# A change to a kernel

A Trainium2 kernel in raw Bass for eight cores. Each change is traced through the code before it is run; then its result is given, and at the end why.

## The inputs

From the reference program:

~~~python
kernel_name = 'mk_adj_resnorm_d2_adj_r2_e01957'
_drawn_inputs = setup_inputs
def setup_inputs(seed: int=0):
    np.random.seed(seed)
    _w = jnp.asarray
    def _rec_inputs():
        import jax
        import jax.numpy as jnp
        _gk = jax.random.key(seed)
        x = -0.0002928 + 1 * jax.random.normal(jax.random.fold_in(_gk, 1), (2048, 512), jnp.float32)
        _a = jax.random.bernoulli(jax.random.fold_in(_gk, 2), 0.000976562, (2048, 2048))
        _a = jnp.logical_or(_a, jnp.swapaxes(_a, -1, -2))
        _a = jnp.logical_or(_a, jnp.eye(2048, dtype=bool))
        _af = _a.astype(jnp.float32)
        adj = _af
        return (x, adj)
    x, adj = _rec_inputs()
    def _L0_gnn_setup():
        import jax, jax.numpy as jnp
        import numpy as np
        N = 2048
        D_IN = 512
        H = 16
        DH = D_IN // H
        ALPHA = 0.2
        MASK_VAL = -65500.0
        key = jax.random.key(seed)
        ks = jax.random.split(key, 7)
        x = jax.random.normal(ks[0], (N, D_IN), dtype=jnp.float32)
        adj = jax.random.randint(ks[1], (N, N), 0, 2).astype(jnp.float32)
        s = 1.0 / np.sqrt(D_IN)
        W_seq = jax.random.normal(ks[2], (D_IN, D_IN), dtype=jnp.float32) * s
        a1 = jax.random.normal(ks[3], (DH,), dtype=jnp.float32) / np.sqrt(DH)
        a2 = jax.random.normal(ks[4], (DH,), dtype=jnp.float32) / np.sqrt(DH)
        W_out = jax.random.normal(ks[5], (D_IN, D_IN), dtype=jnp.float32) * s
        b_out = jax.random.normal(ks[6], (D_IN,), dtype=jnp.float32) * 0.01
        return {'x': x, 'adj': adj, 'W_seq': W_seq, 'a1': a1, 'a2': a2, 'W_out': W_out, 'b_out': b_out}
    _L0_gnn_all = _L0_gnn_setup()
    _L0_gnn_in = {k: v for k, v in _L0_gnn_all.items() if k in ('W_seq', 'a1', 'a2', 'W_out', 'b_out')}
    del _L0_gnn_all
    def _L1_gnn_setup():
        import jax, jax.numpy as jnp
        import numpy as np
        N = 4096
        IN_FEATURES = 512
        OUT_FEATURES = 512
        key = jax.random.key(seed)
        k_x, k_adj, k_w, k_b = jax.random.split(key, 4)
        x = jax.random.normal(k_x, (N, IN_FEATURES), dtype=jnp.float32)
        adj = jax.random.uniform(k_adj, (N, N), dtype=jnp.float32)
        stdv = 1.0 / np.sqrt(OUT_FEATURES)
        weight = jax.random.uniform(k_w, (IN_FEATURES, OUT_FEATURES), dtype=jnp.float32, minval=-stdv, maxval=stdv)
        bias = jax.random.uniform(k_b, (OUT_FEATURES,), dtype=jnp.float32, minval=-stdv, maxval=stdv)
        return {'x': x, 'adj': adj, 'weight': weight, 'bias': bias}
    _L1_gnn_all = _L1_gnn_setup()
    _L1_gnn_in = {k: v for k, v in _L1_gnn_all.items() if k in ('weight', 'bias')}
    del _L1_gnn_all
    return {'x': x, 'adj': adj, 'L0_gnn_W_seq': _L0_gnn_in['W_seq'], 'L0_gnn_a1': _L0_gnn_in['a1'], 'L0_gnn_a2': _L0_gnn_in['a2'], 'L0_gnn_W_out': _L0_gnn_in['W_out'], 'L0_gnn_b_out': _L0_gnn_in['b_out'], 'L1_gnn_weight': _L1_gnn_in['weight'], 'L1_gnn_bias': _L1_gnn_in['bias']}
def setup_inputs(seed=0):
    import zlib
    import numpy as np
    out = dict(_drawn_inputs(seed))
    spreads = {}
    factors = {'L0_gnn_b_out': 3.896, 'L1_gnn_bias': 3.878}
    for name, (base, spread) in spreads.items():
        noise = np.random.default_rng([zlib.crc32(name.encode()), seed]).standard_normal(out[name].shape)
        drawn = base * np.exp(spread * noise) if base else spread * noise
        out[name] = jnp.asarray(drawn.astype(out[name].dtype))
    for name, factor in factors.items():
        out[name] = (out[name] * factor).astype(out[name].dtype)
    return out
~~~

## The kernel

This version passes the check below. Parts that the changes do not touch are left out, as marked.

~~~python
import numpy as np
import concourse.bass as bass
from concourse import mybir
from contextlib import ExitStack
P = 128
N = 2048
D = 512
H = 16
DH = D // H
T = N // P
KC = D // P
CORES = 8
OWN = N // CORES
OT = OWN // P
# ... lines 15 to 17 left out
RT = NR // P
# ... lines 19 to 25 left out
BATCHES = [(2, 4), (4, 6), (6, 8)]
# ... lines 27 to 33 left out
FIRST_MIXED = 3
# ... lines 35 to 40 left out
TABLE = D + 2 * H
BLOCK = 4
STAGED = 8
AUX = D + OWN
GROUPS = [(0, 4), (4, 8), (8, 12), (12, 14), (14, 15), (15, 16)]
PROJECTIONS = 4
HALVED = (0, 1, 2)
ROWS = 5
LONG_ROW = RT % ROWS
CB = BLOCK * P
NB = N // CB
# ... lines 52 to 60 left out
STEEP = 2.0 ** 40
# ... lines 62 to 69 left out
fp32, fp16 = mybir.dt.float32, mybir.dt.float16
fp8, u8, u32, i32 = mybir.dt.float8e4, mybir.dt.uint8, mybir.dt.uint32, mybir.dt.int32
# ... lines 72 to 78 left out
        self.nc, self.ctx, self.stage, self.sems, self.again = nc, ctx, stage, io["sems"], io["again"]
    def sb(self, name, shape, dt):
        return self.ctx.enter_context(self.nc.sbuf_tensor(name, shape, dt))
    def pb(self, name, shape, dt):
        return self.ctx.enter_context(self.nc.psum_tensor(name, shape, dt))
    def sem(self, name):
        if (self.stage, name) not in self.sems:
            taken = self.again.pop() if self.again else self.nc.alloc_semaphore(f"{self.stage}_{name}")
            self.sems[self.stage, name] = taken
        return self.sems[self.stage, name]
# ... lines 89 to 97 left out
        self.bias = r.sb("bias", [P, 2, D], fp32)
        self.x1 = r.sb("x1_own", [P, OT, D], fp32)
        self.g16 = [r.sb(f"edge_sums_{w}", [P, KC, OWN], fp16) for w in ("h", "l")]
class Lists:
    def __init__(self, nc, ctx, io):
# ... lines 103 to 107 left out
        self.first = r.sb("first", [P, SETS], fp32)
        self.end = r.sb("end", [P, SETS], fp32)
# ... lines 110 to 114 left out
        self.before = r.sb("before", [P, P], fp16)
# ... lines 116 to 120 left out
        self.verdict = r.sb("verdict", [P, 3 + SETS], fp32)
        self.ones_row = r.sb("ones_row", [1, P], fp32)
        self.ones16 = r.sb("ones16", [P, P], fp16)
        self.long_row = r.sb("long_row", [P, RT, P], fp16)
        self.row_scores = r.sb("row_scores", [P, SETS, 2, H], fp32)
# ... lines 126 to 131 stand in the diff
        features, held = KC * 2 * CB, BUFFERS * W * TABLE
        room = r.sb("room", [P, max(held, features + ROWS * ROW + N)], fp32)
        self.nodes = room[:, 0:held].rearrange("p (u k c) -> p u k c", u=BUFFERS, k=W)
        self.features = room[:, 0:features]
        self.from_own = room[:, held:held + RT * OWN // 2].bitcast(fp16).rearrange("p (t n) -> p t n", t=RT)
        xs = self.features.rearrange("p (u k n) -> p u k n", k=KC, u=2)
        self.xs = [xs[:, 0], xs[:, 1], xs[:, 0], self.xr[:, OT:OT + KC]]
        edges = room[:, features:features + ROWS * ROW].rearrange("p (u n) -> p u n", n=ROW)
# ... lines 140 to 144 left out
        self.pad_rows = edges[:, ROWS - 1, 0:TABLE]
        self.node = room[:, features + ROWS * ROW:features + ROWS * ROW + N]
def prepare(nc, kept, lists, io):
    with ExitStack() as ctx:
        r = Room(nc, ctx, "prepare", io)
        sb, pb, sem = r.sb, r.pb, r.sem
# ... lines 151 to 153 left out
        wf = sb("wf", [P, KC, D], fp32)
# ... lines 155 to 163 left out
        w2f = (own16.rearrange("p t n -> p (t n)").bitcast(fp32).rearrange("p (k n) -> p k n", k=KC), wf[:])
# ... lines 165 to 171 stand in the diff
            return late_staged[:, first - STAGED:end - STAGED] if first < T - 1 else last_staged
        ranks = lists.places[:, 0:P]
# ... lines 174 to 181 left out
        before = lists.before
        one_each = sb("one_each", [P, OTHER], fp32)
        flag = sb("flag", [P, OTHER], fp32)
        flag16 = sb("flag16", [P, OTHER + 1], fp16)
# ... lines 186 to 192 stand in the diff
        pad_row = sb("pad_row", [P, RT], fp32)
# ... lines 194 to 210 left out
        long_far = sb("long_far", [P, RT], fp32)
        long_rank = sb("long_rank", [P, RT], fp32)
        long_picks = sb("long_picks", [P, RT, P], fp16)
        long_data = sb("long_data", [P, RT, 2], fp16)
        psq = [pb(f"psq{u}", [P, D], fp32) for u in range(PROJECTIONS)]
# ... lines 216 to 222 stand in the diff
        counts = small[:, 0:OTHER + 1]
        listed_at = small[:, 16:16 + 2 * (RT - OT)].rearrange("p (q c) -> p q c", c=2)
        seen = small[:, 32:32 + OTHER]
        long_counts = small[:, 64:64 + RT + 1]
# ... lines 227 to 229 left out
        x_loaded = [sem(f"x_loaded{b}") for b in range(NB)]
# ... lines 231 to 237 stand in the diff
        w_high = sem("w_high")
        w_split = sem("w_split")
        multiplied = sem("multiplied")
        wa_step = sem("wa_step")
# ... lines 242 to 244 left out
        w2_split = sem("w2_split")
        x_high = sem("x_high")
        x_split = sem("x_split")
        projected = sem("projected")
        tile_staged = sem("tile_staged")
        scored = sem("scored")
        tile_scored = sem("tile_scored")
        table_in = sem("table_in")
        seen_counted = sem("seen_counted")
        flag_step = sem("flag_step")
        counted = sem("counted")
        rank_step = sem("rank_step")
# ... lines 257 to 260 left out
        idx_ready = sem("idx_ready")
        degreed = sem("degreed")
        searched = sem("searched")
        long_step = sem("long_step")
        long_counted = sem("long_counted")
        long_picked = sem("long_picked")
# ... lines 267 to 278 left out
        def splits(blocks):
            return blocks + len([b for b in HALVED if b < blocks])
        block = ctx.enter_context(nc.Block())
        @block.sync
        def _(sp):
            def load_x(b):
                if b == 2:
                    sp.wait_ge(x_split, splits(1))
# ... lines 287 to 290 left out
            sp.dma_start(wf[:], split_rows("w_seq")).then_inc(w_loaded, 16)
# ... lines 292 to 296 left out
            load_x(3)
# ... lines 298 to 319 stand in the diff
            for m in (before, ids, kept.idf, kept.idb, lists.ones16, lists.ones_row, one_each):
# ... lines 321 to 326 left out
            for at, value in ((lists.pad_rows[:, 0:H], 0.0), (lists.pad_rows[:, H:2 * H], NONE),
# ... lines 328 to 350 left out
            for at, count in ((most[:, 0:OT], CHUNKS[0]), (most[:, OT:RT - 1], W), (most[:, RT - 1:RT], CHUNKS[RT - 1])):
                nc.gpsimd.memset(at, float(count * P)).then_inc(consts_ready, 1)
# ... lines 353 to 367 left out
            def fetch_edges(t):
                if t >= ROWS:
                    pool.wait_ge(degreed, t - ROWS + 1)
                    pool.wait_ge(searched, t - ROWS + 1)
                if t == ROWS - 1:
                    pool.wait_ge(pad_in, 16)
                nc.gpsimd.indirect_dma_start(rows[t % ROWS], None, io["adj"],
                                             bass.IndirectOffsetOnAxis(ap=idx[:, t:t + 1], axis=0)
                                             ).then_inc(edges_in[t % ROWS], 16)
# ... lines 377 to 389 stand in the diff
            nc.gpsimd.indirect_dma_start(rows[LONG_ROW], None, io["adj"],
                                         bass.IndirectOffsetOnAxis(ap=idx[:, LONG:LONG + 1], axis=0)
                                         ).then_inc(lists.long_edges_in, 16)
        @block.scalar
        def _(act):
            def x_cut(b):
                act.wait_ge(x_loaded[b], 16)
                if b >= 2:
                    act.wait_ge(projected, BLOCK * (b - 1))
                    act.wait_ge(scored, BLOCK * (b - 1))
                for c in np.split(np.arange(CB), 2 if b in HALVED else 1):
                    at = slice(c[0], c[-1] + 1)
                    nc.scalar.activation(xp[0][:, :, b % 2, at], xs[b][:, :, at], ACT.Copy).then_inc(x_high, 1)
            def stage(t):
                act.wait_ge(projected, t + 1)
# ... lines 405 to 411 stand in the diff
                act.wait_ge(scored, t + 1)
                nc.scalar.activation(sc[:, t].rearrange("p s h -> p (s h)"), psc[t % 2][:], ACT.Copy, scale=1.0 / UP)
                nc.scalar.activation(staged(t, t + 1)[:, 0, 0:2 * H], psc[t % 2][:], ACT.Copy, scale=1.0 / UP
                                     ).then_inc(tile_scored, 1)
            def count(t):
                if t < OT:
                    act.wait_ge(own_edges_in[t], 16)
                else:
                    act.wait_ge(edges_in[t % ROWS], 16 * ((t - OT) // ROWS + 1))
                    act.wait_ge(wa_step, KC)
# ... lines 422 to 425 left out
            def w2_cut(m):
                act.wait_ge(w2_loaded[m], 16)
                nc.scalar.activation(kept.w16[m][0][:], w2f[m], ACT.Copy, scale=UP).then_inc(w2_high[m], 1)
# ... lines 429 to 431 left out
            for k in range(0, KC, 2):
                nc.scalar.activation(wp16[0][:, k:k + 2, 0:D], wf[:, k:k + 2], ACT.Copy, scale=UP).then_inc(w_high, 1)
# ... lines 434 to 465 left out
        def _(dve):
# ... lines 467 to 513 left out
            def spread_rows(t):
                at = lists.spreads[:, BASE[t] * P:(BASE[t] + CHUNKS[t]) * P]
                dve.wait_ge(offset_step, 4)
                dve.wait_ge(listing, 1)
                dve.wait_ge(w2_split, 1)
                nc.vector.tensor_scalar(at, lists.places[:, 0:CHUNKS[t] * P], lists.end[:, t:t + 1], None,
                                        ALU.is_lt).then_inc(spread_step, 1)
                dve.wait_ge(spread_step, t + 1)
                nc.vector.scalar_tensor_tensor(at, lists.places[:, 0:CHUNKS[t] * P], lists.first[:, t:t + 1], at,
                                               ALU.is_ge, ALU.mult).then_inc(spread_made, 1)
# ... lines 524 to 559 left out
            for t in range(OTHER):
                nc.vector.tensor_scalar(picks[:, t, :], ranks, in_row[:, t:t + 1], None,
                                        ALU.is_equal).then_inc(picked, 1)
# ... lines 563 to 566 left out
            nc.vector.scalar_tensor_tensor(pad_row[:, OT:RT], listed_at[:, :, 1], 0.0, lists.elsewhere[:, OT:RT, 0],
                                           ALU.is_equal, ALU.mult).then_inc(idx_step, 1)
            nc.vector.scalar_tensor_tensor(pad[:, OT:RT], listed_at[:, :, 1], 0.0, empty_row[:, OT:RT],
                                           ALU.is_equal, ALU.mult).then_inc(idx_step, 1)
            dve.wait_ge(idx_step, 1)
            nc.vector.tensor_tensor(idx[:, OT:RT], listed_at[:, :, 0], pad_row[:, OT:RT], ALU.add).then_inc(idx_ready, 1)
# ... lines 573 to 577 left out
            nc.vector.tensor_tensor(idx_aux[:, OT:RT], listed_at[:, :, 0], pad[:, OT:RT], ALU.add).then_inc(idx_ready, 1)
# ... lines 579 to 581 left out
            dve.wait_ge(wa_step, KC)
# ... lines 583 to 590 left out
            search(4)
            search(5)
# ... lines 593 to 600 stand in the diff
                                    ALU.add).then_inc(long_step, 1)
            dve.wait_ge(degreed, RT)
            nc.vector.scalar_tensor_tensor(is_long[:], degree[:], float(K), listed[:], ALU.is_gt,
                                           ALU.mult).then_inc(long_step, 1)
            dve.wait_ge(long_step, 2)
            nc.vector.tensor_copy(long16[:, 0:RT], is_long[:]).then_inc(long_step, 1)
# ... lines 607 to 612 stand in the diff
                                           ALU.is_equal, ALU.mult).then_inc(list_step, 1)
            dve.wait_ge(list_step, 1)
            nc.vector.tensor_tensor(chosen[:], spread(lists.one_to_eight[:][:, None, :], [P, 2 * CHUNKS[0], K]),
                                    spread(behind[:][:, :, None], [P, 2 * CHUNKS[0], K]), ALU.is_equal).then_inc(list_step, 1)
            dve.wait_ge(list_step, 3)
            nc.vector.tensor_tensor(chosen[:], chosen[:], own_list[:, :, 0:K], ALU.mult).then_inc(list_step, 1)
            dve.wait_ge(list_step, 4)
            nc.vector.tensor_reduce(column[:], chosen[:], AX.X, ALU.add).then_inc(list_step, 1)
# ... lines 621 to 634 stand in the diff
            nc.vector.scalar_tensor_tensor(long_pad[:], lists.long_last[:], float(N), lists.elsewhere[:, 0, 0:1],
                                           ALU.is_equal, ALU.mult).then_inc(unused, 1)
# ... lines 637 to 640 left out
            nc.vector.tensor_scalar(lists.idx_s1[:, LONG:LONG + 1], long_pad[:], float(TABLE // H), None, ALU.mult)
# ... lines 642 to 644 left out
        def _(pe):
            def x_tile(x, k, t):
                return xp[x][:, k, t // BLOCK % 2, t % BLOCK * P:(t % BLOCK + 1) * P]
            def project(t):
                b = t // BLOCK
                pe.wait_ge(x_split, splits(b) + 1 if b in HALVED and t % BLOCK < BLOCK // 2 else splits(b + 1))
                if t >= PROJECTIONS:
                    pe.wait_ge(tile_staged, t - PROJECTIONS + 1)
# ... lines 653 to 665 left out
            def count_long():
                pe.wait_ge(long_step, 5)
                nc.tensor.matmul(long_counts, before[:], long16[:], start=True, stop=False)
                nc.tensor.matmul(long_counts, lists.ones16[:], long_sofar[:], start=False, stop=True).then_inc(long_counted, 1)
# ... lines 670 to 682 left out
            def list_long():
                pe.wait_ge(long_picked, RT)
                for t in range(RT):
# ... lines 686 to 691 stand in the diff
            pe.wait_ge(w_split, KC // 2)
# ... lines 693 to 696 left out
            for j in range(OTHER):
                for t in range(OT):
                    last = nc.tensor.matmul(seen[:, j:j + 1], own16[:, t, OWN + j * P:OWN + (j + 1) * P],
# ... lines 700 to 713 left out
            for t in range(BLOCK + 1, AHEAD + 1):
                project(t)
            pe.wait_ge(wa_split, 1)
            for t in range(BLOCK):
                score(t)
            project(AHEAD + 1)
            for t in range(BLOCK, 2 * BLOCK):
                score(t)
# ... lines 722 to 733 stand in the diff
        r = Room(nc, ctx, "lists", io)
        sb, pb, sem = r.sb, r.pb, r.sem
        nodes, idx = lists.nodes, lists.idx
        wh, wl = kept.w16[0]
        found2 = sb("found2", [P, K], u32)
# ... lines 739 to 793 left out
        al_high = sem("al_high")
        long_masked = sem("long_masked")
        long_searched = sem("long_searched")
        long_found = sem("long_found")
        long_step = sem("long_step2")
# ... lines 799 to 850 left out
        x_split = sem("x_split")
# ... lines 852 to 857 stand in the diff
        own_z = sem("own_z")
# ... lines 859 to 863 left out
        written = sem("written")
# ... lines 865 to 877 left out
        def mixed_in(n):
            if n == FIRST_MIXED:
                return [t for t in range(RT) if ORDER.index(t) < n]
            return [t for t in range(RT) if ORDER.index(t) == n - 1 >= FIRST_MIXED]
# ... lines 882 to 884 left out
            return kept.x1[:, t, :] if t < OT else x1r[:, t % 2, :]
# ... lines 886 to 895 stand in the diff
                for k in range(edges_of(n)):
                    nc.gpsimd.indirect_dma_start(
                        nodes[:, n % BUFFERS, k, :], None, io["table"],
                        bass.IndirectOffsetOnAxis(ap=lists.edges[:, BASE[ORDER[n]] + k:BASE[ORDER[n]] + k + 1], axis=0)
                    ).then_inc(nodes_in[n % BUFFERS], 16)
            def fetch_scores(s):
                nc.gpsimd.indirect_dma_start(
                    lists.row_scores[:, s, 0, :], None, io["table"].rearrange("n (r h) -> (n r) h", h=H),
# ... lines 904 to 916 left out
            def weigh_last(n):
                pool.wait_ge(e_exp, n + 1)
                for k in range(by_dve(n), edges_of(n)):
                    v = nodes[:, n % BUFFERS, k, 2 * H:TABLE].rearrange("p (h d) -> p h d", h=H)
                    nc.gpsimd.tensor_tensor(v, v, spread(el[:, n % 2, k, :][:, :, None], [P, H, DH]),
                                            ALU.mult).then_inc(last_weighed, 1)
# ... lines 923 to 928 stand in the diff
                if n < SETS:
                    if n >= BUFFERS:
                        pool.wait_ge(set_summed, n - BUFFERS + 1)
# ... lines 932 to 937 stand in the diff
                    fetch(n)
                if n - 2 in HELPED:
                    weigh_last(n - 2)
                if n == SETS + 2:
                    pool.wait_ge(x_split, OT)
                    for t in range(OT):
                        nc.gpsimd.tensor_tensor(kept.x1[:, t], kept.x1[:, t], kept.bias[:, 1, :], ALU.add).then_inc(own_biased, 1)
# ... lines 945 to 950 left out
        def _(act):
# ... lines 952 to 956 left out
            def keep_rows(s):
                j, c = TURNS.index(s), CHUNKS[s]
                act.wait_ge(rows_turned, j + 1)
                nc.scalar.activation(edge_rows[:, BASE[s]:BASE[s] + c, :], turning[j % 2][:, 0:c, :], ACT.Copy).then_inc(rows_ready, 1)
            def x1_high(t):
# ... lines 962 to 965 left out
                nc.scalar.activation(xp[:, u, 0], z[:, u], ACT.Identity, bias=shift[:, u], scale=rs[:, u]).then_inc(x1_ready, 1)
                if t < RT - 1:
                    nc.scalar.activation(x1(t), z[:, u], ACT.Identity, bias=shift[:, u], scale=rs[:, u]).then_inc(x1_ready, 1)
            def high(t):
# ... lines 970 to 973 left out
                nc.scalar.activation(hp[:, u, 0], ht[:, u], ACT.Copy).then_inc(h_high, 1)
# ... lines 975 to 982 left out
            def turned(t):
# ... lines 984 to 986 left out
                nc.scalar.activation(h_t[:, t % 2].rearrange("p w k n -> p (w k n)"),
                                     ph[:].rearrange("p w k n -> p (w k n)"), ACT.Copy).then_inc(h_out, 1)
            keep_rows(0)
            keep_rows(1)
            keep_rows(2)
# ... lines 992 to 1002 stand in the diff
                early, late = ([], mixed_in(n)) if LATE_WEIGHTS < n < HELPED[0] else (mixed_in(n), [])
# ... lines 1004 to 1022 left out
            for u in range(2):
# ... lines 1024 to 1027 left out
                nc.scalar.activation(kept.g16[0][:, 2 * u:2 * u + 2], pg[u][:], ACT.Copy).then_inc(sums_high, 1)
        @block.vector
        def _(dve):
            def guards(first, end):
                base = 4 if first else 0
                if first:
                    dve.wait_ge(s1_in, 16 * (end - first))
# ... lines 1035 to 1046 left out
            def spread_rows(s):
                j = TURNS.index(s) - OT
                at = lists.spreads[:, BASE[s] * P:(BASE[s] + CHUNKS[s]) * P]
                nc.vector.tensor_scalar(at, lists.places[:, 0:CHUNKS[s] * P], lists.end[:, s:s + 1], None,
                                        ALU.is_lt).then_inc(spread_step, 1)
                dve.wait_ge(spread_step, j + 1)
                nc.vector.scalar_tensor_tensor(at, lists.places[:, 0:CHUNKS[s] * P], lists.first[:, s:s + 1], at,
                                               ALU.is_ge, ALU.mult).then_inc(spread_made, 1)
# ... lines 1055 to 1072 left out
            def list_batch(i):
                first, end = BATCHES[i]
# ... lines 1075 to 1116 left out
            def h_low(t):
                dve.wait_ge(h_high, t + 1)
# ... lines 1119 to 1124 stand in the diff
                u = t % 2
                dve.wait_ge(y_exp, t + 1)
                nc.vector.scalar_tensor_tensor(ye[:, u], y[:, u], 0.0, ye[:, u], ALU.max, ALU.add).then_inc(y_elu, 1)
            def add_x(t):
                u = t % 2
                dve.wait_ge(y_elu, t + 1)
                if t < OT:
                    dve.wait_ge(lists.aux_own_in, 16)
                else:
                    dve.wait_ge(lists.aux_listed_in, 16 * (RT - OT))
# ... lines 1135 to 1149 left out
            def x_low(t):
                dve.wait_ge(x1_ready, 2 * t + 2)
                nc.vector.tensor_tensor(xp[:, t % 2, 1], x1(t), xp[:, t % 2, 0], ALU.subtract).then_inc(x_split, 1)
            def find_long():
                dve.wait_ge(lists.long_edges_in, 16)
                nc.vector.scalar_tensor_tensor(lists.rest, lists.node, lists.long_last[:], lists.rows[LONG_ROW],
                                               ALU.is_gt, ALU.mult).then_inc(long_masked, 1)
# ... lines 1157 to 1288 left out
        def _(pe):
# ... lines 1290 to 1488 left out
        self.al = r.sb("al", [P, RT, OWN], fp16)
        self.sums = r.sb("edge_sums", [P, KC, OWN], fp32)
def clear(nc, sems):
    with nc.Block() as block:
        @block.sync
        def _(sp):
            for s in sems:
                sp.sem_clear(s)
def dense_values(nc, kept, ways, io):
    with ExitStack() as ctx:
        r = Room(nc, ctx, "dense_values", io)
        sb, pb, sem = r.sb, r.pb, r.sem
# ... lines 1501 to 1503 left out
        wf = sb("dwf", [P, KC, D], fp32)
# ... lines 1505 to 1509 left out
        psq = [pb(f"dpsq{u}", [P, D], fp32) for u in range(2)]
# ... lines 1511 to 1519 left out
        x_split = sem("x_split")
# ... lines 1521 to 1526 left out
        block = ctx.enter_context(nc.Block())
        @block.sync
        def _(sp):
            sp.dma_start(wf[:], io["w_seq"].rearrange("(k p) n -> p k n", p=P)).then_inc(w_loaded, 16)
            for k in range(KC):
                sp.dma_start(xs[:, k, :], io["x_t"][k * P:(k + 1) * P, :]).then_inc(x_loaded[k], 16)
            sp.wait_ge(scores_out, NB)
            sp.dma_start(io["s1_rows"], s1r[:]).then_inc(scores_in, 16)
            sp.wait_ge(scores_in, 16)
        @block.scalar
        def _(act):
            act.wait_ge(exp_in, 1)
            nc.scalar.activation(F[:, 0], tt[:], ACT.Exp).then_inc(exp_out, 1)
            nc.scalar.activation(F[:, 1], tt[:], ACT.Exp, scale=SLOPE).then_inc(exp_out, 1)
            act.wait_ge(w_loaded, 16)
            nc.scalar.activation(wp16[0][:], wf[:], ACT.Copy, scale=UP).then_inc(w_high, 1)
            for k in range(KC):
                act.wait_ge(x_loaded[k], 16)
                nc.scalar.activation(xp[0][:, k], xs[:, k], ACT.Copy).then_inc(x_high, 1)
            for t in range(T):
                act.wait_ge(scaled, 2 * t + 2)
                nc.scalar.activation(V[:, t, :, 0:CV], vt[:, t % 2].rearrange("p h a c -> p h (a c)"),
                                     ACT.Copy).then_inc(v_high, 1)
        @block.vector
        def _(dve):
# ... lines 1552 to 1582 left out
        def _(pe):
            for b in range(NB):
                for t in range(BLOCK):
                    last = nc.tensor.transpose(pst[b][:, t * P:(t + 1) * P], sc[:, BLOCK * b + t, 0, :], kept.idf[:])
                last.then_inc(scores_turned, 1)
            pe.wait_ge(w_split, 1)
            pe.wait_ge(x_split, KC)
            for t in range(T):
                if t >= 2:
                    pe.wait_ge(scaled, 2 * t - 2)
                for k in range(KC):
                    for m, (x, w) in enumerate(PARTS):
                        last = nc.tensor.matmul(psq[t % 2][:], xp[x][:, k, t * P:(t + 1) * P], wp16[w][:, k, :],
                                                start=(k == 0 and m == 0), stop=(k == KC - 1 and m == 2))
                last.then_inc(projected, 1)
def dense_rows(nc, kept, ways, io, half):
    with ExitStack() as ctx:
        r = Room(nc, ctx, "dense_rows", io)
        sb, pb, sem = r.sb, r.pb, r.sem
# ... lines 1602 to 1617 left out
        block = ctx.enter_context(nc.Block())
        @block.sync
        def _(sp):
            for a in range(2):
                sp.dma_start(ways.s1b[a][:], io["s1_rows"][a:a + 1, half * NR:(half + 1) * NR].to_broadcast([P, NR])
                             ).then_inc(heads_in, 16)
            sp.dma_start(alf[:], io["own_cols"][half * NR:(half + 1) * NR, :].rearrange("(t p) i -> p t i", p=P)
                         ).then_inc(al_in, 16)
            for t in range(RT):
                if t >= 2:
                    sp.wait_ge(edges_cast, t - 1)
                n = (half * RT + t) * P
                sp.dma_start(at[:, t % 2], io["adj"][n:n + P, :]).then_inc(edges_in[t % 2], 16)
            sp.wait_ge(heads_in, 32)
        @block.gpsimd
        def _(pool):
            pool.wait_ge(al_in, 16)
            nc.gpsimd.tensor_copy(ways.al[:], alf[:])
            for t in range(RT):
                pool.wait_ge(edges_in[t % 2], 16 * (t // 2) + 16)
                if t >= 2:
                    pool.wait_ge(edges_turned, 2 * (t - 1))
                nc.gpsimd.tensor_copy(ab[:, t % 2], at[:, t % 2]).then_inc(edges_cast, 1)
        @block.scalar
        def _(act):
            act.wait_ge(row_step, 4)
            nc.scalar.activation(ea[:], ea[:], ACT.Exp).then_inc(row_exp, 1)
            for t in range(RT):
                for f in range(2):
                    act.wait_ge(edges_turned, 2 * t + f + 1)
                    nc.scalar.activation(adjT[:, t, f * (T // 2):(f + 1) * (T // 2), :], pat[f][:], ACT.Copy,
                                         scale=float(FP8_ONE)).then_inc(edges_out, 1)
        @block.vector
        def _(dve):
            nc.vector.tensor_tensor(t1[:], kept.sc[:, half * RT:(half + 1) * RT, 0, :],
                                    spread(kept.G[:, None, H:2 * H], [P, RT, H]), ALU.add).then_inc(row_step, 1)
            dve.wait_ge(row_step, 1)
            nc.vector.scalar_tensor_tensor(lr[:], t1[:], SLOPE, t1[:], ALU.mult, ALU.max).then_inc(row_step, 1)
            dve.wait_ge(row_step, 2)
            nc.vector.tensor_tensor(ea[:, :, 0], t1[:], lr[:], ALU.subtract).then_inc(row_step, 1)
            nc.vector.scalar_tensor_tensor(ea[:, :, 1], t1[:], SLOPE, lr[:], ALU.mult, ALU.subtract).then_inc(row_step, 1)
            dve.wait_ge(row_exp, 1)
            nc.vector.tensor_copy(AB[:, :, 0], ea[:, :, 0])
            nc.vector.tensor_scalar(AB[:, :, 1], ea[:, :, 1], -1.0, None, ALU.mult)
        @block.tensor
        def _(pe):
            for t in range(RT):
                pe.wait_ge(edges_cast, t + 1)
                for f in range(2):
                    if t:
                        pe.wait_ge(edges_out, 2 * (t - 1) + f + 1)
                    for b in range(T // 2):
                        c = (f * (T // 2) + b) * P
                        last = nc.tensor.transpose(pat[f][:, b, :], ab[:, t % 2, c:c + P], kept.idb[:])
                    last.then_inc(edges_turned, 1)
def dense_way(nc, kept, io):
    sems, halves = io["sems"], ("dense_rows", "dense_attend", "dense_finish")
# ... lines 1675 to 1686 left out
def dense_attend(nc, ways, io, half):
    with ExitStack() as ctx:
        r = Room(nc, ctx, "dense_attend", io)
        sb, pb, sem = r.sb, r.pb, r.sem
# ... lines 1691 to 1723 left out
        block = ctx.enter_context(nc.Block())
        @block.sync
        def _(sp):
            for h in range(2, H):
                sp.wait_ge(masked, NCH * (h - 1))
                sp.dma_start(s1b[h % 2][:], io["s1_rows"][h:h + 1, half * NR:(half + 1) * NR].to_broadcast([P, NR])
                             ).then_inc(head_in[h % 2], 16)
        @block.scalar
        def _(act):
# ... lines 1733 to 1741 left out
            for h in range(H):
# ... lines 1743 to 1746 left out
                for c in range(NCH):
                    for j in range(CH * c + CH // 2, CH * (c + 1)):
                        ins = nc.scalar.activation(edge[a][:, j, :].bitcast(fp8), s1b[a][:], ACT.Sigmoid,
                                                   bias=S2[:, h, 1, j:j + 1], scale=STEEP, saturate=False)
# ... lines 1751 to 1755 left out
        def _(dve):
# ... lines 1757 to 1794 left out
        def _(pe):
# ... lines 1796 to 1821 left out
        def _(pool):
            def join_plain(it):
                pool.wait_ge(plain_out, 3 * it + 3)
                nc.gpsimd.tensor_tensor(plain[:], asum[:, :, 0:C], asum[:, :, C:CV], ALU.add).then_inc(plain_joined, 1)
                pool.wait_ge(plain_joined, it + 1)
                nc.gpsimd.tensor_tensor(plain[:], plain[:], spread(AB[:, it, 1, :][:, :, None], [P, H, C]),
                                        ALU.mult).then_inc(plain_step, 1)
                pool.wait_ge(plain_step, 2 * it + 1)
                nc.gpsimd.tensor_tensor(hid[:, it], hid[:, it], plain[:], ALU.subtract).then_inc(plain_step, 1)
                pool.wait_ge(plain_step, 2 * it + 2)
            nc.gpsimd.memset(hid[:], 0.0).then_inc(joined, 1)
            pool.wait_ge(joined, 1)
            for it in range(RT):
                if it:
                    join(pool, nc.gpsimd, 2 * it - 1)
                    join_plain(it - 1)
                join(pool, nc.gpsimd, 2 * it)
            join_plain(RT - 1)
def dense_finish(nc, kept, ways, io, half):
    with ExitStack() as ctx:
        r = Room(nc, ctx, "dense_finish", io)
        sb, pb, sem = r.sb, r.pb, r.sem
        hid, al, idb = ways.hid, ways.al, kept.idb
# ... lines 1845 to 1871 left out
        first = OT if half == 0 else 0
        def x1(t):
            return kept.x1[:, t, :] if t < first else x1r[:, t % 2, :]
        block = ctx.enter_context(nc.Block())
        @block.sync
        def _(sp):
            for t in range(RT):
                sp.dma_start(xr[:, t, :], io["x_rows"][(half * RT + t) * P:(half * RT + t + 1) * P, :]).then_inc(x_in[t], 16)
        @block.gpsimd
        def _(pool):
# ... lines 1882 to 1904 left out
        def _(act):
# ... lines 1906 to 1942 left out
        def _(dve):
# ... lines 1944 to 1989 left out
        def _(pe):
# ... lines 1991 to 2020 left out
def write_own(nc, kept, io):
    with ExitStack() as ctx:
        r = Room(nc, ctx, "write", io)
        sb, pb, sem = r.sb, r.pb, r.sem
# ... lines 2025 to 2034 left out
        consts_set, xb_ready, mixed, z_ready, stats_ready, var_ready, eps_added, rstd_ready, o_ready, \
            written = (sem(n + "_own") for n in (
                "consts_set", "xb_ready", "mixed", "z_ready", "stats_ready", "var_ready",
                "eps_added", "rstd_ready", "o_ready", "written"))
        block = ctx.enter_context(nc.Block())
        @block.sync
        def _(sp):
            for t in range(OT):
                sp.wait_ge(o_ready, t + 1)
                sp.dma_start(io["out"][t * P:(t + 1) * P, :], y[:, t]).then_inc(written, 16)
            sp.wait_ge(written, 16 * OT)
        @block.gpsimd
        def _(pool):
            nc.gpsimd.memset(consts[:, 0:1], EPS).then_inc(consts_set, 1)
            nc.gpsimd.memset(consts[:, 1:2], -0.5).then_inc(consts_set, 1)
            for t in range(OT):
                nc.gpsimd.tensor_tensor(xb[:, t], kept.x1[:, t], kept.bias[:, 1, :], ALU.add).then_inc(xb_ready, 1)
            pool.wait_ge(consts_set, 2)
            for t in range(OT):
                pool.wait_ge(var_ready, t + 1)
                nc.gpsimd.tensor_tensor(ve[:, t], mv[:, t, 1:2], consts[:, 0:1], ALU.add).then_inc(eps_added, 1)
                pool.wait_ge(eps_added, t + 1)
                nc.gpsimd.tensor_tensor(rs[:, t], ve[:, t], consts[:, 1:2], ALU.pow).then_inc(rstd_ready, 1)
        @block.vector
        def _(dve):
            for t in range(OT):
                dve.wait_ge(mixed, t + 1)
                dve.wait_ge(xb_ready, t + 1)
                nc.vector.scalar_tensor_tensor(z[:, t], po[t][:], 1.0 / UP, xb[:, t], ALU.mult, ALU.add).then_inc(z_ready, 1)
                dve.wait_ge(z_ready, t + 1)
                nc.vector.bn_stats(st[:, t], z[:, t]).then_inc(stats_ready, 1)
                dve.wait_ge(stats_ready, t + 1)
                nc.vector.bn_aggr(mv[:, t], st[:, t]).then_inc(var_ready, 1)
            for t in range(OT):
                dve.wait_ge(rstd_ready, t + 1)
                nc.vector.tensor_scalar(y[:, t], z[:, t], mv[:, t, 0:1], rs[:, t], ALU.subtract,
                                        ALU.mult).then_inc(o_ready, 1)
        @block.tensor
        def _(pe):
            for t in range(OT):
                for k in range(KC):
                    for m, (x, w) in enumerate(PARTS):
# ... lines 2077 to 2082 stand in the diff
    nc = bass.Bass("TRN2", target_bir_lowering=False)
    io = {name: nc.dram_tensor(name, shape, fp32, kind="ExternalInput").ap() for name, shape in INPUTS.items()}
    io["out"] = nc.dram_tensor("out", [OWN, D], fp32, kind="ExternalOutput").ap()
    io["table"] = nc.dram_tensor("table", [N + P, TABLE], fp32, kind="Internal").ap()
    io["s1_rows"] = nc.dram_tensor("s1_rows", [H, N], fp32, kind="Internal").ap()
    io["sems"], io["again"] = {}, []
    with ExitStack() as ctx:
        kept = Kept(nc, ctx, io)
        with ExitStack() as short:
            lists = Lists(nc, short, io)
            prepare(nc, kept, lists, io)
            attend_lists(nc, kept, lists, io)
# ... lines 2095 to 2104 stand in the diff
    x, adj = np.asarray(x), np.asarray(adj)
    biases = np.concatenate([np.asarray(L0_gnn_b_out), np.asarray(L1_gnn_bias)])
    shared = {"w_seq": L0_gnn_W_seq, "a12": np.concatenate([np.asarray(L0_gnn_a1), np.asarray(L0_gnn_a2)]),
              "w_out": L0_gnn_W_out, "w_gcn": L1_gnn_weight, "biases": np.tile(biases, (P, 1))}
    shared = {name: np.ascontiguousarray(np.asarray(a)) for name, a in shared.items()}
    in_maps = []
    for c in range(CORES):
# ... lines 2112 to 2114 left out
        aux = np.concatenate([np.concatenate([x_c, own_cols], axis=1), np.zeros((P, AUX), x.dtype)])
# ... lines 2116 to 2119 left out
~~~

## The check

Each version is built for the chip and then run in the instruction-level simulator with its race detector on. The run must end, and the outputs must be finite and agree with the reference within bounds. A version can fail by a data race, a semaphore race, a deadlock, NaN or inf, wrong values, a read of memory that it has not written, or a refusal by the build. The simulator fills memory that was never written with NaN and refuses most reads of bytes that still belong to an earlier tile.

## Change 1, to the kernel above

~~~diff
--- before.py
+++ after.py
@@ -126,6 +126,8 @@
         self.aux = r.sb("aux_rows", [P, RT, AUX], fp32)
         self.xr = self.aux[:, :, 0:D]
         self.al = self.aux[:, :, D:AUX]
+        self.idx_aux = r.sb("idx_aux", [P, RT], u32)
+        self.last_table_in = r.sem("last_table_in")
         self.aux_own_in = r.sem("aux_own_in")
         self.aux_listed_in = r.sem("aux_listed_in")
         self.long_edges_in = r.sem("long_edges_in")
@@ -165,7 +167,7 @@
         picks = lists.spreads[:, 0:OTHER * P].rearrange("p (t r) -> p t r", r=P)
         early_staged = sb("staged", [P, STAGED, TABLE], fp32)
         late_staged = lists.features[:, 0:(T - 1 - STAGED) * TABLE].rearrange("p (u c) -> p u c", c=TABLE)
-        last_staged = wf[:].rearrange("p k n -> p (k n)")[:, 0:TABLE].rearrange("p (u c) -> p u c", u=1)
+        last_staged = lists.pad_rows.rearrange("p (u c) -> p u c", u=1)
         def staged(first, end):
             if first < STAGED:
                 return early_staged[:, first:end]
@@ -186,7 +188,7 @@
         sofar = sb("sofar", [P, OTHER + 1], fp16)
         far = sb("far", [P, OTHER], fp32)
         rank = sb("rank", [P, OTHER], fp32)
-        idx_aux = sb("idx_aux", [P, RT], u32)
+        idx_aux = lists.idx_aux
         empty_row = lists.empty_row
         warm = sb("warm", [P, 2], fp32)
         pad = sb("pad", [P, RT], fp32)
@@ -216,7 +218,7 @@
         psc = [pb(f"psc{u}", [P, 2 * H], fp32) for u in range(2)]
         small = pb("small", [P, BANK], fp32)
         turns = pb("turns", [P, BANK], fp32)
-        plong = turns[:].bitcast(fp16).rearrange("p (t n) -> p t n", t=RT)
+        plong = psq[0][:].bitcast(fp16).rearrange("p (t n) -> p t n", t=RT)
         own_list = turns[:, 0:2 * CHUNKS[0] * COLUMNS].rearrange("p (c n) -> p c n", n=COLUMNS)
         own_sums = turns[:, BANK // 2:BANK // 2 + 2 * OT].rearrange("p (a t) -> p a t", a=2)
         other_sums = psc[0][:, 0:2 * (RT - OT)].rearrange("p (a t) -> p a t", a=2)
@@ -231,7 +233,6 @@
         own_edges_in = [sem(f"own_edges_in{t}") for t in range(OT)]
         edges_in = [sem(f"edges_in{u}") for u in range(ROWS)]
         w2_loaded = [sem(f"w2_loaded{m}") for m in range(2)]
-        bias_loaded = sem("bias_loaded")
         filled = sem("filled")
         warmed = sem("warmed")
         consts_ready = sem("consts_ready")
@@ -298,22 +299,18 @@
             sp.wait_ge(pad_filled, 3)
             sp.dma_start(io["table"][N:N + P, :], lists.pad_rows).then_inc(pad_in, 16)
             load_x(2)
-            sp.dma_start(kept.bias[:].rearrange("p m n -> p (m n)"), io["biases"]).then_inc(bias_loaded, 16)
             sp.wait_ge(seen_counted, 1)
             sp.dma_start(w2f[0], split_rows("w_out")).then_inc(w2_loaded[0], 16)
             sp.wait_ge(w_split, KC // 2)
             sp.wait_ge(multiplied, 2 * KC)
             sp.dma_start(w2f[1], split_rows("w_gcn")).then_inc(w2_loaded[1], 16)
-            sp.wait_ge(wa_step, KC)
-            sp.dma_start(lists.aux[:, 0:OT, :], io["aux"][0:OWN, :].rearrange("(t p) n -> p t n", p=P)
-                         ).then_inc(lists.aux_own_in, 16)
             table = io["table"].rearrange("(t p) c -> p t c", p=P)
             for first, end in GROUPS:
                 sp.wait_ge(tile_staged, end)
                 sp.wait_ge(tile_scored, end)
-                sp.dma_start(table[:, first:end, :], staged(first, end)).then_inc(table_in, 16)
-            sp.wait_ge(table_in, 16 * len(GROUPS))
-            sp.wait_ge(bias_loaded, 16)
+                sp.dma_start(table[:, first:end, :], staged(first, end)
+                             ).then_inc(table_in if end < T else lists.last_table_in, 16)
+            sp.wait_ge(table_in, 16 * (len(GROUPS) - 1))
         @block.gpsimd
         def _(pool):
             nc.gpsimd.memset(warm[:, 0:1], 0.0).then_inc(warmed, 1)
@@ -377,13 +374,6 @@
             pool.wait_ge(idx_ready, 1)
             for t in range(OT, RT):
                 fetch_edges(t)
-            pool.wait_ge(idx_ready, 2)
-            pool.wait_ge(wa_step, KC)
-            pool.wait_ge(x_split, splits(NB))
-            for t in range(OT, RT):
-                nc.gpsimd.indirect_dma_start(lists.aux[:, t, :], None, io["aux"],
-                                             bass.IndirectOffsetOnAxis(ap=idx_aux[:, t:t + 1], axis=0)
-                                             ).then_inc(lists.aux_listed_in, 16)
             pool.wait_ge(long_idx, 1)
             pool.wait_ge(degreed, RT)
             pool.wait_ge(searched, RT)
@@ -405,7 +395,7 @@
                 if t == STAGED:
                     act.wait_ge(x_split, splits(3))
                 if t == T - 1:
-                    act.wait_ge(w2_split, 2)
+                    act.wait_ge(searched, ROWS)
                 nc.scalar.activation(staged(t, t + 1)[:, 0, 2 * H:TABLE], psq[t % PROJECTIONS][:], ACT.Copy, scale=1.0 / UP
                                      ).then_inc(tile_staged, 1)
             def stage_scores(t):
@@ -593,8 +583,6 @@
             degrees(0, OT)
             search(6)
             offsets(0, OT, own_sums)
-            for t in range(OT):
-                spread_rows(t)
             search(7)
             degrees(OT, RT)
             nc.vector.tensor_scalar(long_data[:, :, 1], found[:, :, K - 1], -1.0, float(N), ALU.mult,
@@ -607,6 +595,16 @@
             nc.vector.tensor_tensor_scan(long_sofar[:, 1:RT + 1], one_each[:, 0:RT], is_long[:], 0.0, ALU.mult,
                                          ALU.add).then_inc(long_step, 1)
             nc.vector.tensor_scalar(long_far[:], is_long[:], -NEVER, NEVER, ALU.mult, ALU.add).then_inc(long_step, 1)
+            for t in range(OT):
+                spread_rows(t)
+            dve.wait_ge(long_counted, 1)
+            dve.wait_ge(long_step, 5)
+            nc.vector.tensor_tensor(long_rank[:], long_counts[:, 0:RT], long_far[:], ALU.add).then_inc(long_step, 1)
+            nc.vector.tensor_scalar(lists.verdict[:, 1:2], long_counts[:, RT:RT + 1], float(P), None, ALU.is_gt)
+            dve.wait_ge(long_step, 6)
+            for t in range(RT):
+                nc.vector.tensor_scalar(long_picks[:, t, :], ranks, long_rank[:, t:t + 1], None,
+                                        ALU.is_equal).then_inc(long_picked, 1)
             dve.wait_ge(list_out, 1)
             nc.vector.tensor_tensor(behind[:], lists.own_place[:], own_list[:, :, K], ALU.subtract).then_inc(list_step, 1)
             nc.vector.scalar_tensor_tensor(spare[:], own_list[:, :, K + 1], 0.0, spread(empty_row[:, 0:1], [P, 2 * CHUNKS[0]]),
@@ -621,14 +619,6 @@
             dve.wait_ge(list_step, 5)
             nc.vector.tensor_tensor(lists.edges[:, 0:2 * CHUNKS[0]], column[:], spare[:], ALU.add).then_inc(list_step, 1)
             offsets(OT, RT, other_sums)
-            dve.wait_ge(long_counted, 1)
-            dve.wait_ge(long_step, 5)
-            nc.vector.tensor_tensor(long_rank[:], long_counts[:, 0:RT], long_far[:], ALU.add).then_inc(long_step, 1)
-            nc.vector.tensor_scalar(lists.verdict[:, 1:2], long_counts[:, RT:RT + 1], float(P), None, ALU.is_gt)
-            dve.wait_ge(long_step, 6)
-            for t in range(RT):
-                nc.vector.tensor_scalar(long_picks[:, t, :], ranks, long_rank[:, t:t + 1], None,
-                                        ALU.is_equal).then_inc(long_picked, 1)
             dve.wait_ge(long_listed, 1)
             nc.vector.tensor_scalar(lists.long_last[:], long_at[:, 1:2], -1.0, float(N), ALU.mult, ALU.add).then_inc(unused, 1)
             dve.wait_ge(unused, 1)
@@ -686,6 +676,7 @@
                     last = nc.tensor.matmul(long_at, long_picks[:, t, :], long_data[:, t, :], start=(t == 0),
                                             stop=(t == RT - 1))
                 last.then_inc(long_listed, 1)
+                pe.wait_ge(tile_staged, T - BLOCK + 1)
                 for t in range(RT):
                     last = nc.tensor.transpose(plong[:, t, :], long_picks[:, t, :], kept.idb[:])
                 last.then_inc(long_turned, 1)
@@ -722,12 +713,12 @@
             for t in range(2 * BLOCK, T):
                 project(t)
                 score(t)
-                if t == T - 2:
+                if t == T - BLOCK:
                     prefix(0, OT, own_sums)
+            count_long()
             list_own()
             pe.wait_ge(tile_scored, T)
             prefix(OT, RT, other_sums)
-            count_long()
             list_long()
 def attend_lists(nc, kept, lists, io):
     with ExitStack() as ctx:
@@ -852,6 +843,7 @@
         gathered = sem("gathered")
         first_sums = sem("first_sums")
         sums_high = sem("sums_high")
+        bias_loaded = sem("bias_loaded")
         sums_low = sem("sums_low")
         own_biased = sem("own_biased")
         own_mixed = sem("own_mixed")
@@ -886,10 +878,12 @@
         block = ctx.enter_context(nc.Block())
         @block.sync
         def _(sp):
+            sp.dma_start(lists.aux[:, 0:OT, :], io["aux"][0:OWN, :].rearrange("(t p) n -> p t n", p=P)
+                         ).then_inc(lists.aux_own_in, 16)
+            sp.dma_start(kept.bias[:].rearrange("p m n -> p (m n)"), io["biases"]).then_inc(bias_loaded, 16)
             for t in range(OT):
                 sp.wait_ge(own_ready, t + 1)
                 sp.dma_start(io["out"][t * P:(t + 1) * P, :], y_own[:, t]).then_inc(written, 16)
-            sp.wait_ge(written, 16 * OT)
         @block.gpsimd
         def _(pool):
             def fetch(n):
@@ -923,6 +917,7 @@
             for c, value in enumerate((EPS, -0.5, -1.0)):
                 nc.gpsimd.memset(consts[:, c:c + 1], value).then_inc(consts_set, 1)
             pool.wait_ge(consts_set, 3)
+            pool.wait_ge(lists.last_table_in, 16)
             for n in range(SETS + RSTD_AT + 1):
                 for t in mixed_in(n - RSTD_AT):
                     rstd(t)
@@ -932,6 +927,10 @@
                     if ORDER[n] == LONG:
                         for t in list(range(OT, RT)) + [LONG]:
                             fetch_scores(t)
+                        for t in range(OT, RT):
+                            nc.gpsimd.indirect_dma_start(lists.aux[:, t, :], None, io["aux"],
+                                                         bass.IndirectOffsetOnAxis(ap=lists.idx_aux[:, t:t + 1], axis=0)
+                                                         ).then_inc(lists.aux_listed_in, 16)
                         pool.wait_ge(listed_chunks, 2)
                     elif ORDER[n] >= OT:
                         pool.wait_ge(listed_chunks, (1, 3, 4)[(ORDER[n] - OT) // 2])
@@ -992,11 +991,12 @@
             keep_rows(3)
             edge_exp(0)
             keep_rows(LONG)
-            act.wait_ge(lists.aux_own_in, 16)
-            act.wait_ge(lists.aux_listed_in, 16 * (RT - OT))
-            act.wait_ge(long_masked, 1)
-            nc.scalar.activation(lists.from_own, lists.al, ACT.Copy).then_inc(al_high, 1)
             for n in SLOTS:
+                if n == FIRST_MIXED:
+                    act.wait_ge(lists.aux_own_in, 16)
+                    act.wait_ge(lists.aux_listed_in, 16 * (RT - OT))
+                    act.wait_ge(long_masked, 1)
+                    nc.scalar.activation(lists.from_own, lists.al, ACT.Copy).then_inc(al_high, 1)
                 if n - 1 == ORDER.index(LONG):
                     act.wait_ge(set_summed, n)
                     nc.scalar.activation(part[:, 0], bank(n - 1)[:], ACT.Copy).then_inc(part_high, 1)
@@ -1119,6 +1119,7 @@
                 nc.vector.tensor_tensor(hp[:, t % 2, 1], ht[:, t % 2], hp[:, t % 2, 0], ALU.subtract).then_inc(h_split, 1)
             def biased(t):
                 dve.wait_ge(mixed, t + 1)
+                dve.wait_ge(bias_loaded, 16)
                 nc.vector.scalar_tensor_tensor(y[:, t % 2], pm[:], 1.0 / UP, kept.bias[:, 0, :], ALU.mult,
                                                ALU.add).then_inc(y_ready, 1)
             def elu(t):
@@ -2077,6 +2078,11 @@
                         last = nc.tensor.matmul(po[t][:], kept.g16[x][:, k, t * P:(t + 1) * P], (wh, wl)[w][:, k, :],
                                                 start=(k == 0 and m == 0), stop=(k == KC - 1 and m == 2))
                 last.then_inc(mixed, 1)
+def result_landed(nc, io):
+    with nc.Block() as block:
+        @block.sync
+        def _(sp):
+            sp.wait_ge(io["sems"]["lists", "written"], 16 * OT)
 INPUTS = {"x_t": [D, N], "x_rows": [N, D], "adj": [N, N], "aux": [N + P, AUX], "own_cols": [N, OWN], "w_seq": [D, D],
           "a12": [2 * DH], "w_out": [D, D], "w_gcn": [D, D], "biases": [P, 2 * D]}
 def build_program():
@@ -2095,10 +2101,12 @@
         dense = nc.values_load(kept.dense[0:1, 0:1])
         with nc.If(dense > 0):
             nc.all_engine_barrier()
+            result_landed(nc, io)
             dense_way(nc, kept, io)
             io["again"] = [s for (stage, name), s in io["sems"].items() if stage == "dense_finish"]
             clear(nc, io["again"])
             write_own(nc, kept, io)
+        result_landed(nc, io)
     return nc
 def kernel(x, adj, L0_gnn_W_seq, L0_gnn_a1, L0_gnn_a2, L0_gnn_W_out, L0_gnn_b_out, L1_gnn_weight, L1_gnn_bias):
     from concourse.bass_utils import run_bass_kernel_spmd
~~~

### Trace

1. Hunks in order.
- `Lists` gains `idx_aux` (32 B per partition, formerly in `prepare`) and semaphore `last_table_in`.
- `last_staged` moves from `wf` to `lists.pad_rows`, which is `edges[:, ROWS - 1, 0:TABLE]`.
- `plong` moves from bank `turns` to `psq[0]`.
- SP in `prepare` loses the bias load, the own aux load and the wait on `wa_step`. The last table group increments `last_table_in`.
- Pool in `prepare` loses the listed aux gathers.
- ACT `stage(T - 1)` waits `searched >= 5` instead of `w2_split >= 2`.
- DVE: `spread_rows` moves later; the long rank and picks move before `list_out`.
- PE: a `tile_staged >= 13` wait before the `plong` transposes; prefix after tile 12, not 14; `count_long` before `list_own`.
- `attend_lists`: SP loads own aux and bias and drops its final `written` wait. Pool waits `last_table_in` and gathers aux at LONG. ACT moves `al_high` into slot 3. DVE `biased` waits `bias_loaded`.
- `result_landed` waits `written` twice in the program.

2. Sizes. N is 2048; `half * NR` over two halves gives NR = 1024, so RT = 8, OT = 2, T = 16 and LONG_ROW = 8 % 5 = 3. The printed growth is 32 bytes in the lists' lifetime, and the space total cannot be formed.

3. Does tile 15's staging overwrite live edge rows? `fetch_edges` runs t = 2..7 into rows 2, 3, 4, 0, 1, 2; the long row uses row 3. Only t = 4 uses row 4. The pad DMA reads row 4; Pool waits `pad_in >= 16` at t = 4, before issuing that gather. `search(4)` follows the gather, and `searched >= 5` covers searches 0..4. DVE's reads and the pad read are therefore behind ACT's wait.

ACT's own read in `count(4)` is another matter: `stage(15)` itself does not wait on `degreed`. It is safe if, between `count(4)` and `stage(15)` on ACT, a wait or an explicit drain covers that read. The calls stand in left-out lines 434 to 465, so this one stays open.

4. Can that wait deadlock? `search(4)` needs gather 4, which needs `idx_ready` and `pad_in`; gathers 2..4 skip the `degreed` wait since t < 5. `search(4)` stands after `dve.wait_ge(wa_step, KC)`, with no printed need of tile 15. PE has no projection 16 waiting on tile 15. No cycle appears in printed lines.

5. The shape of `last_staged`: `pad_rows` is [P, TABLE], rearranged to [P, 1, TABLE]. `staged(15, 16)` returns it and `[:, 0, 2 * H:TABLE]` is in range. With `wf` no longer reused, dropping `w2_split >= 2` from ACT exposes nothing: the second weight remains in `wf` untouched.

6. Table writes. There are six groups; five increment `table_in`, to 80, and SP waits 16 * 5 = 80. The sixth has `end == T` and gives `last_table_in` 16. Its source lies in `room`, which outlives `prepare`. Pool waits `last_table_in >= 16` before its loop, hence before `fetch(0)` and every `fetch_scores`. Both the table's read and any `nodes` write over the pad row follow that wait. `from_own` is written by ACT after `aux_listed_in`, whose gathers Pool issues after the same wait.

DVE's `find_long` writes `lists.rest`, whose placement is in left-out lines 140 to 144. If it were row 4, DVE's write would need an order against the outgoing DMA; the printed lines do not show that it is row 4.

7. `plong` in `psq[0]`: 8 * 128 fp16 is 2048 bytes, one bank. The tiles in `psq[0]` are 0, 4, 8 and 12. `tile_staged >= 13` means tile 12 has been read by ACT, and no later projection uses the bank. PE also waited `tile_scored >= 16` earlier. The move (or a further PE wait) is needed because `long_picked` now comes before DVE reads `own_list` in `turns`; with `plong` elsewhere, these transposes do not touch that bank. The fp16 PE transpose has even unit-step runs, which the Trainium skill's PSUM page says land at their own addresses.

8. DVE against PE. DVE makes `long_step` 1 to 5, then spreads, then waits `long_counted`. PE's `count_long` needs `long_step >= 5` only. DVE makes rank (6) and the eight picks, then waits `list_out`. PE's `list_own` follows `count_long` and uses the spreads already made. DVE then reaches `offsets(OT, RT)`; PE's second prefix waits `tile_scored >= 16`, closed by step 4. `list_long` waits eight picks, already made. No cycle.

Could the `small` bank collide? `count_long` writes after `long_step` 5, so DVE's earlier reads of `listed_at` are done; `long_at` is written only after `long_picked` 8, which trails DVE's reads of `long_counts`.

9. The prefix after tile 12 instead of 14. It needs the own degrees, which DVE produces after `search(5)`. Gather 5 needs `degreed >= 1` and `searched >= 1`. If ACT counted its own rows only after `stage(13)`, PE would stop; that order is in left-out lines. The own edges have no dependence on `idx_ready`, so printed lines give no cycle.

10. Aux. `xs[3]` occupies aux rows OT to OT + KC, in `prepare` only. The gathers now run in the next block and use `lists.idx_aux`, written by DVE in `prepare` under the aliased name. SP's own load fills rows 0 and 1. `add_x` keeps its waits on both semaphores: 16 for own, 16 * 6 = 96 for listed.

11. `al_high` at slot 3. Pool issues the six gathers when `ORDER[n] == LONG`. The same branch fetches scores for sets 2..7, so LONG appears to precede them, near n = 2; `ORDER` itself is left out. Pool there waits at most `set_summed >= n - BUFFERS + 1`, for early sets, and issues the gathers before its `listed_chunks` wait. Slots before 3 do not wait for aux. A cycle would need a consumer of `al_high` before slot 3; `mixed_in` returns its first tiles at n = 3, which fits.

12. Bias. DVE waits 16 in `biased`. Pool's add of `kept.bias[:, 1, :]` waits `x_split >= OT`, which DVE increments in `x_low`, downstream of `biased` for the same tile. That chain closes it without a direct wait. `write_own` is later still.

13. Output. SP issues two writes with no closing wait. `y_own` is a view of `lists.nodes`, whose storage is released while the DMA may be in flight. Between release and reuse stands `values_load`; on the dense path `result_landed` waits 32 before `dense_way`. The key `("lists", "written")` matches the stage. `clear` receives semaphores of `prepare` and of the dense stages, not this one, so the final wait of 32 is met on both paths.

14. Forecast. No printed line leads to a fault. The riskiest new access is tile 15's staging in edge row 4 with its outgoing DMA left pending across the block; `act.wait_ge(searched, ROWS)` and `pool.wait_ge(lists.last_table_in, 16)` close the visible sides. The residue is a race through unseen `rest` or ACT's count order, then a deadlock through the earlier prefix. A pass is expected.

Verdict before the run: it passes the check (chance of passing: 66 in 100).

### Result

The version passed the check. It also gave the right result on a Trainium2 chip.

## Why change 1 passed

A near version failed with a semaphore race:

~~~text
SemaphoreRace: SP (I-80) waits for semaphore $100 lists_table_in >= 80, which can be met by SP (I-64) (incremented it to 16), SP (I-67) (incremented it to 32), SP (I-70) (incremented it to 48), SP (I-73) (incremented it to 64), SP (I-76) (incremented it to 80) and also by SP (I-67) (incremented it to 32), SP (I-70) (incremented it to 48), SP (I-73) (incremented it to 64), SP (I-76) (incremented it to 80), SP (I-79) (incremented it to 96): on hardware the wait may pass after either.
~~~

From that version to this one:

~~~diff
--- before.py
+++ after.py
@@ -128,5 +128,5 @@
         self.al = self.aux[:, :, D:AUX]
         self.idx_aux = r.sb("idx_aux", [P, RT], u32)
-        self.table_in = r.sem("table_in")
+        self.last_table_in = r.sem("last_table_in")
         self.aux_own_in = r.sem("aux_own_in")
         self.aux_listed_in = r.sem("aux_listed_in")
@@ -251,4 +251,5 @@
         scored = sem("scored")
         tile_scored = sem("tile_scored")
+        table_in = sem("table_in")
         seen_counted = sem("seen_counted")
         flag_step = sem("flag_step")
@@ -308,6 +309,7 @@
                 sp.wait_ge(tile_staged, end)
                 sp.wait_ge(tile_scored, end)
-                sp.dma_start(table[:, first:end, :], staged(first, end)).then_inc(lists.table_in, 16)
-            sp.wait_ge(lists.table_in, 16 * (len(GROUPS) - 1))
+                sp.dma_start(table[:, first:end, :], staged(first, end)
+                             ).then_inc(table_in if end < T else lists.last_table_in, 16)
+            sp.wait_ge(table_in, 16 * (len(GROUPS) - 1))
         @block.gpsimd
         def _(pool):
@@ -916,5 +918,5 @@
                 nc.gpsimd.memset(consts[:, c:c + 1], value).then_inc(consts_set, 1)
             pool.wait_ge(consts_set, 3)
-            pool.wait_ge(lists.table_in, 16 * len(GROUPS))
+            pool.wait_ge(lists.last_table_in, 16)
             for n in range(SETS + RSTD_AT + 1):
                 for t in mixed_in(n - RSTD_AT):
@@ -2099,4 +2101,5 @@
         dense = nc.values_load(kept.dense[0:1, 0:1])
         with nc.If(dense > 0):
+            nc.all_engine_barrier()
             result_landed(nc, io)
             dense_way(nc, kept, io)
~~~

The easiest place to break is the end of `prepare` on SP. Six table DMAs go out, but SP waits for only five, and leaves the last, `(15, 16)`, in flight into `attend_lists`. A wait below the total is sound only if the sixth DMA's increment cannot stand in for one of the five: it goes to another semaphore, or it is ordered after the wait or after those five increments.

Here `.then_inc(table_in if end < T else lists.last_table_in, 16)` gives the first five groups `table_in`, which totals exactly 80. Pool's `pool.wait_ge(lists.last_table_in, 16)` covers the sixth before any gather from the table.

In the near version all six counted on one semaphore. The message names the wait, SP (I-80), `>= 80`, and shows two sets of five increments that meet it: I-64 to I-76, or I-67 to I-79. The second set leaves out I-64. So passing the wait did not prove that the first group had been read out of `early_staged`, which `prepare` releases. Pool's wait there was for all 96, so the table itself was covered. The repair also adds `nc.all_engine_barrier()` on the dense path; the message does not concern it, since the wait that it names stands earlier, in `prepare`.

The rule is in the message, and the Trainium skill's DMA page gives the hardware side: engines finish independently, and a later DMA's early completions can fill an earlier one's count. No chip run of the near version is shown; this version gave the right result on a chip.

The trace in hindsight. The forecast was right. Step 6 decided it: five increments to 80, the sixth on `last_table_in`, and Pool's wait before `fetch(0)`. It did not say why the sixth counts elsewhere, or that the 80 guards `early_staged`, `late_staged` and the table rows of the first five groups.

Step 11 is incomplete: its "fetches scores for sets 2..7" omits LONG; the loop is `list(range(OT, RT)) + [LONG]`.

Steps 3, 6, 9 and 11 rested on left-out lines: the ACT order, the place of `rest`, and `ORDER`; step 11's position near n = 2 was a guess. The pass shows that the earlier prefix and the `searched` wait did not deadlock, and that no race was reported over row 4 in the run.

To carry over. When a change stops waiting for the last of several DMAs, check whether that DMA still increments the semaphore whose partial count is waited on; a count below the total identifies no particular transfers while all of them may be in flight together.
